# A change to a kernel

A Trainium2 kernel in raw Bass. Each change is traced through the code before it is run; then its result is given, and at the end why.

## The inputs

From the reference program:

~~~python
kernel_name = 'mk_conv_seq_d1_conv_nchw512_026e51'
_drawn_inputs = setup_inputs
def setup_inputs(seed: int = 0):
    np.random.seed(seed)
    _w = jnp.asarray
    def _rec_inputs():
        import jax
        import jax.numpy as jnp
        _gk = jax.random.key(seed)
        x = -0.000125 + 0.9999 * jax.random.normal(jax.random.fold_in(_gk, 1), (16, 512, 64, 64), jnp.float32)
        return x
    x = _rec_inputs()
    def _L0_conv_setup():
        import jax, jax.numpy as jnp
        import numpy as np
        B, C, H, W = (16, 512, 64, 64)
        CQ = C // 8
        NEG_INF = -1e+30
        key = jax.random.key(seed)
        ks = jax.random.split(key, 8)
        x = jax.random.normal(ks[0], (B, C, H, W), dtype=jnp.float32)
        Wq = jax.random.normal(ks[1], (CQ, C), dtype=jnp.float32) * 0.02
        bq = jnp.zeros((CQ,), dtype=jnp.float32)
        Wk = jax.random.normal(ks[2], (CQ, C), dtype=jnp.float32) * 0.02
        bk = jnp.zeros((CQ,), dtype=jnp.float32)
        Wv = jax.random.normal(ks[3], (C, C), dtype=jnp.float32) * 0.02
        bv = jnp.zeros((C,), dtype=jnp.float32)
        gamma = jnp.array([0.5], dtype=jnp.float32)
        return {'x': x, 'Wq': Wq, 'bq': bq, 'Wk': Wk, 'bk': bk, 'Wv': Wv, 'bv': bv, 'gamma': gamma}
    _L0_conv_all = _L0_conv_setup()
    _L0_conv_in = {k: v for k, v in _L0_conv_all.items() if k in ('Wq', 'bq', 'Wk', 'bk', 'Wv', 'bv', 'gamma', )}
    del _L0_conv_all
    return {
        "x": x,
        "L0_conv_Wq": _L0_conv_in["Wq"],
        "L0_conv_bq": _L0_conv_in["bq"],
        "L0_conv_Wk": _L0_conv_in["Wk"],
        "L0_conv_bk": _L0_conv_in["bk"],
        "L0_conv_Wv": _L0_conv_in["Wv"],
        "L0_conv_bv": _L0_conv_in["bv"],
        "L0_conv_gamma": _L0_conv_in["gamma"],
    }
def setup_inputs(seed=0):
    import zlib
    import numpy as np
    out = dict(_drawn_inputs(seed))
    spreads = {'L0_conv_bq': (0.0, 0.461), 'L0_conv_bk': (0.0, 0.8), 'L0_conv_bv': (0.0, 0.1)}
    factors = {}
    for name, (base, spread) in spreads.items():
        noise = np.random.default_rng([zlib.crc32(name.encode()), seed]).standard_normal(out[name].shape)
        drawn = base * np.exp(spread * noise) if base else spread * noise
        out[name] = jnp.asarray(drawn.astype(out[name].dtype))
    for name, factor in factors.items():
        out[name] = (out[name] * factor).astype(out[name].dtype)
    return out
~~~

## The kernel

This version passes the check below. Lines that stand in the diff are not repeated here, as marked.

~~~python
from contextlib import ExitStack
import concourse.bass as bass
from concourse import mybir
ALU = mybir.AluOpType
ACT = mybir.ActivationFunctionType
F32 = mybir.dt.float32
F32R = mybir.dt.float32r
F16 = mybir.dt.float16
I32 = mybir.dt.int32
AX_X = mybir.AxisListType.X
RMAX = bass.bass_isa.ReduceOp.max
P = 128
NEG_INF = -1e30
P_SCALE = 2.0 ** 12
V_EXP = 14
MANT = 1 << 23
def criss_cross(nc, x, wqk_t, bqk, wv_t, wv, bv, gamma, out):
    B, C, H, W = x.shape
    CH = C // P
    CQ = wqk_t.shape[1] // 2
    HALF = H // 2
    PIX = H * W
    assert CQ == 64 and H == W == 64 and C == CH * P and bqk.shape[0] == P
    UNITS = 8
    ROWS = HALF // UNITS
    SPLITS = HALF // 2
    GROUPS = HALF // 4
    SET = 8
    SETS = HALF // SET
    APPLY = [("row", 0)] + [("col", g) for g in range(SETS)] + [("row", g) for g in range(1, SETS)]
# ... lines 31 to 41 stand in the diff
    v_dram = nc.dram_tensor("v_dram", (H, PITCH, 2 * C), F16, kind="Internal").ap()
    with ExitStack() as ctx:
        def sb(name, shape, dt):
            return ctx.enter_context(nc.sbuf_tensor(name, shape, dt))
        def sem(name):
            return ctx.enter_context(nc.semaphore(name))
        xs = sb("xs", [P, CH, H, W], F32)
        wv_hi = sb("wv_hi", [P, CH, C], F32R)
        wv_lo = sb("wv_lo", [P, CH, C], F32R)
        wqk_hi = sb("wqk_hi", [P, CH, P], F32R)
        wqk_lo = sb("wqk_lo", [P, CH, P], F32R)
        split_lo = sb("split_lo", [P, 2, 2, CH, P], F32R)
        s_row = sb("s_row", [P, HALF, 64], F32)
        s_col = sb("s_col", [P, HALF, 64], F32)
        pt = sb("pt", [P, 2, 2, SET, P], F16)
        ident = sb("ident", [P, P], F32)
        own = sb("own", [P, 64], F32)
        neg_inf = sb("neg_inf", [P, 1], F32)
        zero = sb("zero", [P, 1], F32)
        tick = sb("tick", [P, 2], F32)
        bqk_sb = sb("bqk_sb", [P, 1], F32)
        gamma_sb = sb("gamma_sb", [P, 1], F32)
        bv_sb = sb("bv_sb", [P, CH], F32)
        gbv = sb("gbv", [P, CH], F32)
        gsc = sb("gsc", [P, 1], F32)
        l1 = sb("l1", [P, CH], F32)
        l1p = sb("l1p", [P, 1], F32)
        l1_all = sb("l1_all", [P, 1], F32)
        amax_u = sb("amax_u", [P, UNITS], F32)
        amax_p = sb("amax_p", [P, 1], F32)
        amax_all = sb("amax_all", [P, 1], F32)
        bound = sb("bound", [P, 1], F32)
        expo = sb("expo", [P, 1], I32)
        v_mul = sb("v_mul", [P, 1], F32)
        v_inv = sb("v_inv", [P, 1], F32)
        out_mul = sb("out_mul", [P, 1], F32)
        m_row = sb("m_row", [P, HALF], F32)
        m_col = sb("m_col", [P, HALF], F32)
        t_row = sb("t_row", [P, HALF], F32)
        mj_row = sb("mj_row", [P, HALF], F32)
        mj_col = sb("mj_col", [P, HALF], F32)
        r_row = sb("r_row", [P, HALF], F32)
        r_col = sb("r_col", [P, HALF], F32)
        def shared(*tensors):
            made = []
            for name, shape, dt in tensors[:-1]:
                with nc.sbuf_tensor(name, shape, dt) as t:
                    made.append(t)
# ... lines 90 to 96 stand in the diff
            pass
        v_low = sb("v_low", [P, HALF // 2, 2, C], F16)
        with nc.sbuf_tensor("wv_t_sb", [P, CH, C], F32) as wv_t_sb, \
                nc.sbuf_tensor("wv_sb", [P, CH, C], F32) as wv_sb, \
                nc.sbuf_tensor("wqk_sb", [P, CH, P], F32) as wqk_sb:
            pass
        with nc.sbuf_tensor("k_high", [P, PIX], F32R) as k_high, \
                nc.sbuf_tensor("k_low", [P, PIX], F32R) as k_low:
            pass
        v_high = sb("v_high", [P, HALF // 2, 2, C], F16)
        def v_tile(t):
            return v_low[:, t] if t < HALF // 2 else v_high[:, t - HALF // 2]
        ps = ctx.enter_context(nc.psum_tensor("ps", [P, 8, 512], F32))
        S_BANK, OUT_BANK, V_BANK, QK_BANK, PT_BANK = 0, 0, 4, 6, 4
        V_BANKS = 4
        w_loaded = sem("w_loaded")
        w_split = sem("w_split")
        consts = sem("consts")
        ident_zero = sem("ident_zero")
        ident_made = sem("ident_made")
        own_step = sem("own_step")
        l1_step = sem("l1_step")
        x_loaded = [sem(f"x_loaded{i}") for i in range(UNITS)]
        stored = [sem(f"stored{i}") for i in range(UNITS)]
        hi_split = sem("hi_split")
        lo_split = sem("lo_split")
        lo_split_pool = sem("lo_split_pool")
# ... lines 124 to 130 stand in the diff
        amax_step = sem("amax_step")
        amax_done = sem("amax_done")
        stat = sem("stat")
        scale_step = sem("scale_step")
        shifted = sem("shifted")
        exped = sem("exped")
        probs = sem("probs")
        v_mm = sem("v_mm")
        v_hi = sem("v_hi")
        v_lo = sem("v_lo")
        v_stored = sem("v_stored")
        col_loaded = [sem(f"col_loaded{i}") for i in range(RING)]
        biased = sem("biased")
        pt_mm = sem("pt_mm")
        pt_out = sem("pt_out")
        pt_hi = sem("pt_hi")
        pt_lo = sem("pt_lo")
        out_mm = sem("out_mm")
        added = sem("added")
        def ap(base, dims):
            return bass.AP(base.tensor, base.offset, [base.ap[0], *[list(d) for d in dims]])
        def x_rows(r, n):
# ... lines 153 to 162 stand in the diff
            return part[:, ROWS * P * i:ROWS * P * (i + 1)]
        def col_keys(t, part):
            return ap(part[:, t:t + 1], [(HALF, 2), (1, 2), (W, H)])
        def unit_pairs(t, b, i):
            chans = t[b].rearrange("(c p) h w -> p c h w", p=P)
            rows = [slice(a * HALF + ROWS * i, a * HALF + ROWS * (i + 1)) for a in range(2)]
            return [(chans[:, :, r, :].rearrange("p c h w -> p c (h w)"),
# ... lines 170 to 191 stand in the diff
        def sums_and_place(kind, t, sums):
            if kind == "row":
# ... lines 194 to 210 stand in the diff
            def load(b, i):
                for src, dst in unit_pairs(x, b, i):
                    sp.dma_start(dst, src).then_inc(x_loaded[i], 16)
            sp.dma_start(wqk_sb[:], wqk_t.rearrange("(c p) n -> p c n", p=P)).then_inc(w_loaded, 16)
            sp.dma_start(bqk_sb[:], bqk).then_inc(w_loaded, 16)
            sp.dma_start(gamma_sb[:], gamma).then_inc(w_loaded, 16)
            sp.dma_start(bv_sb[:], bv).then_inc(w_loaded, 16)
            load(0, 0)
            sp.dma_start(wv_t_sb[:], wv_t.rearrange("(c p) n -> p c n", p=P)).then_inc(w_loaded, 16)
            sp.dma_start(wv_sb[:], wv.rearrange("(c p) n -> p c n", p=P)).then_inc(w_loaded, 16)
            for i in range(1, UNITS):
                load(0, i)
            def image(b, following):
                for i in range(UNITS):
# ... lines 225 to 231 stand in the diff
                    for a in range(2):
                        sp.dma_start(v_dram[2 * t + a, 0:W, :],
# ... lines 234 to 239 stand in the diff
                    for a in range(2):
                        sp.dma_start(
                            v_ring[64 * a:64 * a + 64, n % RING].rearrange("p t s c -> p (t s c)"),
                            v_dram[:, a * HALF + 2 * n:a * HALF + 2 * n + 2, :].rearrange("h t c -> h (t c)"),
                        ).then_inc(col_loaded[n % RING], 16)
                for i in range(UNITS + LAG):
                    if i < UNITS:
                        sp.wait_ge(added, b * TILES + max(COL_TO, HALF + ROWS * (i + 1)))
                        for dst, src in unit_pairs(out, b, i):
                            sp.dma_start(dst, src).then_inc(stored[i], 16)
                    if i >= LAG and following:
                        sp.wait_ge(stored[i - LAG], b * 32 + 32)
                        load(b + 1, i - LAG)
            with sp.Fori(0, B - 1) as b:
                image(b, True)
            image(B - 1, False)
            for i in range(UNITS):
                sp.wait_ge(stored[i], 32 * B)
        @block.tensor
        def _(pe):
            pe.wait_ge(w_split, 4)
            pe.wait_ge(consts, 3)
            pe.wait_ge(ident_made, 1)
            def products(dst, chunks):
                for c, (lh, ll, rh, rl) in enumerate(chunks):
                    pe.matmul(dst, lh, rh, start=(c == 0), stop=False)
                    pe.matmul(dst, lh, rl, start=False, stop=False)
# ... lines 267 to 279 stand in the diff
                        pe.wait_ge(qk_lo, b * UNITS + UNITS - (V_BANKS - 1 - t))
                    last = products(ps[:, V_BANK + t % V_BANKS, :],
                                    [(hi[:, c], lo[:, c], wv_hi[:, c], wv_lo[:, c]) for c in range(CH)])
                    last.then_inc(v_mm, 1)
            with pe.Fori(0, B) as b:
                for s in range(SPLITS):
                    if s % 2 == 0 and s >= 4:
                        pe.wait_ge(qk_lo, b * UNITS + s // 2 - 1)
# ... lines 288 to 299 stand in the diff
                        t = 4 * (n % GROUPS) + k
                        dst = ps[:, S_BANK + 2 * (n % 2) + k // 2, 256 * (k % 2):256 * (k % 2) + 256]
                        pair = t - k % 2
                        if n < GROUPS:
                            queries = q_parts[:, P * t:P * t + P]
                            keys = [part[:, P * pair:P * pair + 2 * P] for part in (k_high, k_low)]
                        else:
                            queries = q_cols[:, t]
                            keys = [col_keys(pair, part) for part in (k_high, k_low)]
# ... lines 309 to 327 stand in the diff
                    pe.wait_ge(pt_hi, b * len(APPLY) + g + 1)
                    pe.wait_ge(pt_lo, b * len(APPLY) + g + 1)
                    for k in range(SET):
                        t, i = SET * n + k, SET * g + k
                        if i >= 4:
                            pe.wait_ge(added, b * TILES + i - 3)
                        if kind == "row":
                            v = v_tile(t)
                        else:
                            turn, place = divmod(t // 2, RING)
                            if t % 2 == 0:
                                pe.wait_ge(col_loaded[place], b * (HALF // 2 // RING * 32) + (turn + 1) * 32)
                            v = v_ring[:, place, t % 2]
                        for c in range(CH):
                            if kind == "row":
                                dst = ps[:, OUT_BANK + i % 4, P * c:P * c + P]
                            else:
                                dst = ap(ps[:, OUT_BANK + i % 4, 64 * c:64 * c + 1], [(256, 2), (1, 64)])
                            v_high_part, v_low_part = (v[:, part, P * c:P * c + P] for part in range(2))
                            p_high, p_low = (pt[:, g % 2, part, k] for part in range(2))
                            pe.matmul(dst, v_high_part, p_high, start=True, stop=False)
                            pe.matmul(dst, v_high_part, p_low, start=False, stop=False)
                            last = pe.matmul(dst, v_low_part, p_high, start=False, stop=True)
                        last.then_inc(out_mm, 1)
        @block.scalar
        def _(act):
            act.wait_ge(w_loaded, 16 * 6)
            act.activation(wqk_hi[:], wqk_sb[:], ACT.Copy).then_inc(w_split, 1)
            act.activation(wv_hi[:], wv_t_sb[:], ACT.Copy).then_inc(w_split, 1)
            act.wait_ge(w_split, 4)
# ... lines 358 to 368 stand in the diff
                for i in range(UNITS):
                    for s in (2 * i + AHEAD, 2 * i + AHEAD + 1):
                        if s < SPLITS + 2:
                            split(b, s)
                    act.wait_ge(qk_mm, b * SPLITS + 2 * i + 2)
                    for lo, part in ((0, q_parts), (64, k_high)):
# ... lines 375 to 382 stand in the diff
                    tile_step, half_step = (P, 64) if n < GROUPS else (64, P)
                    for a in range(2):
                        src = ap(ps[64 * a:64 * a + 64, S_BANK + 2 * (n % 2), half_step * a:half_step * a + 1],
                                 [(512, 2), (256 + tile_step, 2), (1, 64)])
                        t = 4 * (n % GROUPS)
# ... lines 388 to 403 stand in the diff
                        last.then_inc(biased, 1)
                    if j in (EXP_AT, EXP_AT + 1):
                        n = j - EXP_AT
# ... lines 407 to 423 stand in the diff
            dve.memset(pt[:], 0.0).then_inc(consts, 1)
            dve.memset(neg_inf[:], NEG_INF).then_inc(consts, 1)
            dve.wait_ge(w_loaded, 16 * 6)
            dve.wait_ge(w_split, 2)
            dve.tensor_tensor(wqk_lo[:], wqk_sb[:], wqk_hi[:].bitcast(F32), ALU.subtract).then_inc(w_split, 1)
            dve.tensor_tensor(wv_lo[:], wv_t_sb[:], wv_hi[:].bitcast(F32), ALU.subtract).then_inc(w_split, 1)
            dve.tensor_reduce(l1[:], wv_sb[:], AX_X, ALU.add, apply_absolute_value=True).then_inc(l1_step, 1)
            dve.wait_ge(l1_step, 1)
            dve.tensor_reduce(l1p[:], l1[:], AX_X, ALU.max).then_inc(l1_step, 1)
            dve.tensor_scalar(gbv[:], bv_sb[:], gamma_sb[:, 0:1], None, ALU.mult).then_inc(consts, 1)
            dve.tensor_scalar(gsc[:], gamma_sb[:], 1.0 / P_SCALE, None, ALU.mult).then_inc(l1_step, 1)
            dve.wait_ge(l1_step, 4)
            dve.wait_ge(own_step, 4)
            dve.wait_ge(consts, 3)
            def swap(dst, src):
                for q, r in ((0, 0), (1, 2), (2, 1), (3, 3)):
                    last = dve.transpose(dst[32 * r:32 * r + 32, :], src[32 * q:32 * q + 32, :])
                return last
            with dve.Fori(0, B) as b:
                def split_next(s):
                    if s < SPLITS and not by_pool(s):
# ... lines 445 to 450 stand in the diff
                    split_next(2 * i + AHEAD)
                    split_next(2 * i + AHEAD + 1)
                    dve.wait_ge(qk_hi, b * UNITS + i + 1)
                    for lo, dst, high in ((0, q_parts[64:128], q_parts[0:64]), (64, k_low[64:128], k_high[64:128])):
                        last = dve.scalar_tensor_tensor(
                            out=unit_pixels(dst, i), in0=ps[lo:lo + 64, QK_BANK + i % 2, :],
# ... lines 457 to 465 stand in the diff
                dve.tensor_scalar(bound[:], amax_all[:], l1_all[:, 0:1], 2.0 ** -90, ALU.mult,
                                  ALU.max).then_inc(scale_step, 1)
                dve.wait_ge(scale_step, b * 4 + 1)
                dve.tensor_scalar(expo[:], bound[:].bitcast(I32), 0x7F800000, None,
                                  ALU.bitwise_and).then_inc(scale_step, 1)
                dve.wait_ge(scale_step, b * 4 + 2)
                dve.tensor_scalar(v_inv[:].bitcast(I32), expo[:], float(-V_EXP * MANT), None, ALU.add)
                dve.tensor_scalar(v_mul[:].bitcast(I32), expo[:], -1.0, float((254 + V_EXP) * MANT), ALU.mult,
# ... lines 474 to 490 stand in the diff
                        swap(t_row, m_col).then_inc(stat, 1)
                        step(4)
                        dve.tensor_tensor(mj_row[:], m_row[:], t_row[:], ALU.max).then_inc(stat, 1)
# ... lines 494 to 501 stand in the diff
                        dve.tensor_reduce(m_row[:], s_row[:], AX_X, ALU.add)
                        dve.tensor_reduce(m_col[:], s_col[:], AX_X, ALU.add).then_inc(stat, 1)
                        step(7)
                        swap(t_row, m_col).then_inc(stat, 1)
                        step(8)
                        dve.tensor_tensor(mj_row[:], m_row[:], t_row[:], ALU.add).then_inc(stat, 1)
                        step(9)
                        dve.reciprocal(r_row[:], mj_row[:]).then_inc(stat, 1)
                        step(10)
                        dve.tensor_scalar(mj_row[:], r_row[:], P_SCALE, None, ALU.mult).then_inc(stat, 1)
                        step(11)
                        swap(mj_col, mj_row).then_inc(stat, 1)
                        step(12)
                    if j in (EXP_AT + 3, EXP_AT + 4):
                        s, r = ((s_row, mj_row), (s_col, mj_col))[j - EXP_AT - 3]
                        dve.tensor_tensor(s[:], s[:], over_line(r), ALU.mult).then_inc(probs, 1)
                dve.wait_ge(biased, b * UNITS + UNITS)
                dve.wait_ge(scale_step, b * 4 + 4)
                for g, (kind, n) in enumerate(APPLY):
                    for k in range(SET):
                        t, i = SET * n + k, SET * g + k
                        if i in (COL_FROM, COL_TO):
                            dve.wait_ge(added, b * TILES + i)
                        dve.wait_ge(out_mm, b * TILES + i + 1)
                        bank = ps[:, OUT_BANK + i % 4, :]
                        sums, place = sums_and_place(kind, t, bank)
                        dve.scalar_tensor_tensor(out=place, in0=sums, scalar=out_mul[:, 0:1], in1=place,
                                                 op0=ALU.mult, op1=ALU.add).then_inc(added, 1)
        @block.gpsimd
        def _(pool):
            pool.memset(ident[:], 0.0).then_inc(ident_zero, 1)
            pool.memset(zero[:], 0.0).then_inc(ident_zero, 1)
            pool.memset(own[:], 0.0).then_inc(ident_zero, 1)
            pool.wait_ge(ident_zero, 3)
            pool.affine_select(out=ident[:], in_=ident[:], compare_op=ALU.not_equal, fill=1.0, base=0,
                               pattern=[[-1, P]], channel_multiplier=1).then_inc(ident_made, 1)
            pool.wait_ge(ident_made, 1)
            for q in range(4):
                if q:
                    pool.wait_ge(own_step, q)
                part = own[32 * q:32 * q + 32, :]
                pool.affine_select(out=part, in_=part, compare_op=ALU.not_equal, fill=1.0, base=q % 2,
                                   pattern=[[-1, 64]], channel_multiplier=2).then_inc(own_step, 1)
            pool.wait_ge(own_step, 4)
            pool.wait_ge(l1_step, 2)
            pool.partition_all_reduce(l1_all[:], l1p[:], P, RMAX).then_inc(l1_step, 1)
            def wait(semaphore, value, n):
                pool.wait_ge(semaphore, value)
                pool.tensor_tensor(tick[:, n:n + 1], zero[:], zero[:], ALU.add)
            with pool.Fori(0, B) as b:
                def split_next(s):
                    if by_pool(s) and s < SPLITS + 2:
                        split_low(pool, b, s)
                for s in range(AHEAD):
                    split_next(s)
                for i in range(UNITS):
                    split_next(2 * i + AHEAD)
                    split_next(2 * i + AHEAD + 1)
                    pool.wait_ge(qk_lo, b * UNITS + i + 1)
                    for a in range(2):
                        src = ap(q_parts[:, ROWS * P * i + W * a:ROWS * P * i + W * a + 1],
                                 [(P, ROWS), (HALF, 2), (1, HALF)]).bitcast(F32)
                        dst = ap(q_cols[:, 0, HALF * a + ROWS * i:HALF * a + ROWS * i + 1],
# ... lines 565 to 583 stand in the diff
    import numpy as np
    import concourse.bacc as bacc
    from concourse.bass_utils import run_bass_kernel_spmd
    nc = bacc.Bacc("TRN2", target_bir_lowering=False, num_devices=1)
    wq, wk, wv = (np.asarray(w) for w in (L0_conv_Wq, L0_conv_Wk, L0_conv_Wv))
    given = {
        "x": np.asarray(x),
        "wqk_t": np.concatenate([wq.T, wk.T], axis=1),
        "bqk": np.concatenate([np.asarray(L0_conv_bq), np.asarray(L0_conv_bk)]).reshape(-1, 1),
        "wv_t": wv.T,
        "wv": wv,
        "bv": np.asarray(L0_conv_bv).reshape(-1, 128).T,
        "gamma": np.broadcast_to(np.asarray(L0_conv_gamma).reshape(1, 1), (128, 1)),
    }
    arrays = {f"{name}_dram": np.ascontiguousarray(a) for name, a in given.items()}
    args = [nc.dram_tensor(name, a.shape, mybir.dt.from_np(a.dtype), kind="ExternalInput").ap()
            for name, a in arrays.items()]
    shape, dtype = _OUT
    args.append(nc.dram_tensor("out_dram", shape, mybir.dt.from_np(np.dtype(dtype)), kind="ExternalOutput").ap())
    criss_cross(nc, *args)
    return run_bass_kernel_spmd(nc, [arrays], core_ids=[0]).results[0]["out_dram"]
~~~

## The check

Each version is built for the chip and then run in the instruction-level simulator with its race detector on. The run must end, and the outputs must be finite and agree with the reference within bounds. A version can fail by a data race, a semaphore race, a deadlock, NaN or inf, wrong values, a read of memory that it has not written, or a refusal by the build. The simulator fills memory that was never written with NaN and refuses most reads of bytes that still belong to an earlier tile.

## Change 1, to the kernel above

~~~diff
--- before.py
+++ after.py
@@ -31,11 +31,14 @@
     TILES = SET * len(APPLY)
     COL_FROM, COL_TO = 8, 8 + HALF
     LAG = 2
-    EXP_AT = 3
-    EARLY = 4
+    EXP_AT = 4
+    EARLY = 2
+    ALL_SPLITS = 2 * SPLITS - EARLY // 2
     QK_SLOTS = 4
     POOL_QK = (0, 4, 8, 12)
     AHEAD = 3
+    FIRST_SET_AT = 24
+    EARLY_AMAX = 3
     STATS = 12
     RING = 4
     PITCH = W + 2
@@ -90,7 +93,7 @@
             name, shape, dt = tensors[-1]
             return made + [sb(name, shape, dt)]
         pt_whole, split_hi = shared(("pt_whole", [P, 2, SET, 64], F32), ("split_hi", [P, 2, 2, CH, P], F32R))
-        q_parts, v_ring = shared(("q_parts", [P, PIX], F32R), ("v_ring", [P, RING, 2, 2, C], F16))
+        pt_first, q_parts, v_ring = shared(("pt_first", [P, SET, 64], F32), ("q_parts", [P, PIX], F32R), ("v_ring", [P, RING, 2, 2, C], F16))
         with nc.sbuf_tensor("q_cols", [P, HALF, P], F32R) as q_cols, \
                 nc.sbuf_tensor("more_hi", [P, 2, 2, CH, P], F32R) as more_hi, \
                 nc.sbuf_tensor("more_lo", [P, 2, 2, CH, P], F32R) as more_lo:
@@ -124,7 +127,7 @@
         qk_mm = sem("qk_mm")
         qk_hi = sem("qk_hi")
         qk_lo = sem("qk_lo")
-        k_copied = sem("k_copied")
+        k_copied = [sem(f"k_copied{i}") for i in range(UNITS)]
         q_turned = sem("q_turned")
         s_mm = sem("s_mm")
         s_out = sem("s_out")
@@ -153,10 +156,14 @@
             return ap(xs[:, 0, r, :], [(HALF * W, 2 * CH), (1, n * W)])
         def x_tiles(j):
             return ap(xs[:, 0, 2 * j, :], [(W, 2), (HALF * W, 2 * CH), (1, W)])
+        def rows_of(s):
+            return s if s < SPLITS else s - SPLITS + EARLY // 2
+        def split_for_v(t):
+            return 0 if t < EARLY else SPLITS + (t - EARLY) // 2
         def slot(part, s):
             if s < SPLITS and s % QK_SLOTS >= 2:
                 return {"hi": more_hi, "lo": more_lo}[part][:, s % 2]
-            return {"hi": split_hi, "lo": split_lo}[part][:, s % 2]
+            return {"hi": split_hi, "lo": split_lo}[part][:, rows_of(s) % 2]
         def by_row(split):
             return split.rearrange("p r c (a w) -> p r (c a) w", a=2)
         def unit_pixels(part, i):
@@ -170,22 +177,25 @@
                      xs[:, :, r, :].rearrange("p c h w -> p c (h w)")) for r in rows]
         def over_line(stats):
             return stats[:].unsqueeze(2).to_broadcast([P, HALF, 64])
+        def pt_bank(g):
+            return PT_BANK + g % 2 if g else S_BANK
         def transposed(g, a, k):
-            pairs = ps[64 * k:64 * k + 64, PT_BANK + g % 2, :].rearrange("p (i n) -> p i n", n=P)
+            pairs = ps[64 * k:64 * k + 64, pt_bank(g), :].rearrange("p (i n) -> p i n", n=P)
             return pairs[:, :, 64 * a:64 * a + 64]
         def placed(g, part, a, k):
             pairs = pt[64 * a:64 * a + 64, g % 2, part].rearrange("p (i k) n -> p i k n", k=2)
             return pairs[:, :, k, 64 * a:64 * a + 64]
-        def whole(g, a, k):
-            pairs = pt_whole[64 * a:64 * a + 64, g % 2].rearrange("p (i k) n -> p i k n", k=2)
-            return pairs[:, :, k]
+        def whole(g):
+            return pt_whole[:, g % 2] if g else pt_first[:]
+        def placed_whole(g, a, k):
+            return whole(g)[64 * a:64 * a + 64].rearrange("p (i k) n -> p i k n", k=2)[:, :, k]
         def by_pool(s):
             return s >= SPLITS or s in POOL_QK
-        DVE_SPLITS = sum(not by_pool(s) for s in range(2 * SPLITS))
+        DVE_SPLITS = sum(not by_pool(s) for s in range(ALL_SPLITS))
         def wait_lo_split(eng, b, s):
             if by_pool(s):
                 n = sum(by_pool(r) for r in range(s + 1))
-                eng.wait_ge(lo_split_pool, b * (2 * SPLITS - DVE_SPLITS) + n)
+                eng.wait_ge(lo_split_pool, b * (ALL_SPLITS - DVE_SPLITS) + n)
             else:
                 n = sum(not by_pool(r) for r in range(s + 1))
                 eng.wait_ge(lo_split, b * DVE_SPLITS + n)
@@ -194,17 +204,24 @@
                 return sums.rearrange("p (c n) -> p c n", n=W), x_rows(t, 1)
             return sums.rearrange("p (a n) -> p a n", a=2), ap(xs[:, 0, 0, t:t + 1], [(HALF, 2), (W, CH * H)])
         def split_low(eng, b, s):
-            eng.wait_ge(hi_split, b * 2 * SPLITS + s + 1)
+            eng.wait_ge(hi_split, b * ALL_SPLITS + s + 1)
             if s < SPLITS:
                 eng.wait_ge(x_loaded[s // 2], b * 32 + 32)
             slot_free(eng, b, s)
-            eng.tensor_tensor(by_row(slot("lo", s)), x_tiles(s % SPLITS), by_row(slot("hi", s)).bitcast(F32),
+            eng.tensor_tensor(by_row(slot("lo", s)), x_tiles(rows_of(s)), by_row(slot("hi", s)).bitcast(F32),
                               ALU.subtract).then_inc(lo_split_pool if by_pool(s) else lo_split, 1)
         def slot_free(eng, b, s):
-            if s >= SPLITS + 2:
-                eng.wait_ge(v_mm, b * HALF + 2 * (s - SPLITS - 2) + 2)
-            elif s >= QK_SLOTS:
+            if s < QK_SLOTS:
+                return
+            j = rows_of(s)
+            if s == QK_SLOTS:
+                eng.wait_ge(v_mm, b * HALF + EARLY)
+            elif s < SPLITS:
                 eng.wait_ge(qk_mm, b * SPLITS + s - QK_SLOTS + 1)
+            elif j <= 2:
+                eng.wait_ge(qk_mm, b * SPLITS + SPLITS - QK_SLOTS + j % 2 + 1)
+            else:
+                eng.wait_ge(v_mm, b * HALF + 2 * j - 2)
         block = ctx.enter_context(nc.Block())
         @block.sync
         def _(sp):
@@ -225,7 +242,7 @@
                     for part, made in ((k_high, qk_hi), (k_low, qk_lo)):
                         sp.wait_ge(made, b * UNITS + i + 1)
                         sp.dma_start(unit_pixels(part[0:64], i).bitcast(F32),
-                                     unit_pixels(part[64:128], i).bitcast(F32)).then_inc(k_copied, 16)
+                                     unit_pixels(part[64:128], i).bitcast(F32)).then_inc(k_copied[i], 16)
                 for t in range(HALF):
                     sp.wait_ge(v_hi, b * HALF + t + 1)
                     sp.wait_ge(v_lo, b * HALF + t + 1)
@@ -234,6 +251,7 @@
                                      v_tile(t)[64 * a:64 * a + 64].rearrange("p s c -> p (s c)")
                                      ).then_inc(v_stored, 16)
                 sp.wait_ge(v_stored, b * (HALF * 32) + HALF * 32)
+                sp.wait_ge(pt_lo, b * len(APPLY) + 1)
                 for n in range(HALF // 2):
                     if n >= RING:
                         sp.wait_ge(out_mm, b * TILES + COL_FROM + 2 * (n - RING) + 2)
@@ -267,13 +285,13 @@
                     last = pe.matmul(dst, ll, rh, start=False, stop=(c == CH - 1))
                 return last
             def split_ready(b, s):
-                pe.wait_ge(hi_split, b * 2 * SPLITS + s + 1)
+                pe.wait_ge(hi_split, b * ALL_SPLITS + s + 1)
                 wait_lo_split(pe, b, s)
             def v_tiles(b, start, end):
                 for t in range(start, end):
-                    hi, lo = (slot(part, SPLITS + t // 2)[:, t % 2] for part in ("hi", "lo"))
+                    hi, lo = (slot(part, split_for_v(t))[:, t % 2] for part in ("hi", "lo"))
                     if t % 2 == 0:
-                        split_ready(b, SPLITS + t // 2)
+                        split_ready(b, split_for_v(t))
                     if t >= V_BANKS:
                         pe.wait_ge(v_lo, b * HALF + t - V_BANKS + 1)
                     elif t >= V_BANKS - 2:
@@ -288,12 +306,16 @@
                     split_ready(b, s)
                     dst = ps[:, QK_BANK + s // 2 % 2, 256 * (s % 2):256 * (s % 2) + 256]
                     hi, lo = slot("hi", s), slot("lo", s)
-                    products(dst, [(wqk_hi[:, c], wqk_lo[:, c], hi[:, :, c], lo[:, :, c]) for c in range(CH)]).then_inc(qk_mm, 1)
-                v_tiles(b, 0, EARLY)
-                pe.wait_ge(qk_lo, b * UNITS + UNITS)
-                pe.wait_ge(k_copied, b * (32 * UNITS) + 32 * UNITS)
-                pe.wait_ge(q_turned, b * UNITS + UNITS)
+                    products(dst, [(wqk_hi[:, c], wqk_lo[:, c], hi[:, :, c], lo[:, :, c])
+                                   for c in range(CH)]).then_inc(qk_mm, 1)
+                    if s == 0:
+                        v_tiles(b, 0, EARLY)
                 for n in range(2 * GROUPS):
+                    if n < GROUPS:
+                        pe.wait_ge(qk_lo, b * UNITS + n + 1)
+                        pe.wait_ge(k_copied[n], b * 32 + 32)
+                    elif n == GROUPS:
+                        pe.wait_ge(q_turned, b * UNITS + UNITS)
                     if n >= 2:
                         pe.wait_ge(s_out, b * 2 * GROUPS + n - 1)
                     for k in range(4):
@@ -309,19 +331,21 @@
                         pe.matmul(dst, queries, keys[0], start=True, stop=False)
                         last = pe.matmul(dst, queries, keys[1], start=False, stop=True)
                     last.then_inc(s_mm, 1)
-                v_tiles(b, EARLY, HALF)
                 def transposes(g):
                     kind, n = APPLY[g]
                     src = s_row if kind == "row" else s_col
-                    if g < 2:
-                        pe.wait_ge(v_lo, b * HALF + HALF - V_BANKS + g + 1)
+                    if g in (1, 2):
+                        pe.wait_ge(v_lo, b * HALF + HALF - V_BANKS + g % 2 + 1)
                     for k in range(SET // 2):
                         t = SET * n + 2 * k
-                        last = pe.transpose(ps[:, PT_BANK + g % 2, P * k:P * k + P],
+                        last = pe.transpose(ps[:, pt_bank(g), P * k:P * k + P],
                                             src[:, t:t + 2, :].rearrange("p k u -> p (k u)"), ident[:])
                     last.then_inc(pt_mm, 1)
+                v_tiles(b, EARLY, FIRST_SET_AT)
+                pe.wait_ge(probs, b * 2 + 1)
+                transposes(0)
+                v_tiles(b, FIRST_SET_AT, HALF)
                 pe.wait_ge(probs, b * 2 + 2)
-                transposes(0)
                 for g, (kind, n) in enumerate(APPLY):
                     if g + 1 < len(APPLY):
                         transposes(g + 1)
@@ -358,11 +382,10 @@
             act.wait_ge(l1_step, 1)
             act.wait_ge(consts, 3)
             def split(b, s):
-                j = s % SPLITS
-                if s < SPLITS and j % 2 == 0:
-                    act.wait_ge(x_loaded[j // 2], b * 32 + 32)
+                if s < SPLITS and s % 2 == 0:
+                    act.wait_ge(x_loaded[s // 2], b * 32 + 32)
                 slot_free(act, b, s)
-                act.activation(by_row(slot("hi", s)), x_tiles(j), ACT.Copy).then_inc(hi_split, 1)
+                act.activation(by_row(slot("hi", s)), x_tiles(rows_of(s)), ACT.Copy).then_inc(hi_split, 1)
             with act.Fori(0, B) as b:
                 for s in range(AHEAD):
                     split(b, s)
@@ -375,8 +398,6 @@
                         last = act.activation(unit_pixels(part[lo:lo + 64], i), ps[lo:lo + 64, QK_BANK + i % 2, :],
                                               ACT.Identity, bias=bqk_sb[lo:lo + 64, :])
                     last.then_inc(qk_hi, 1)
-                for j in range(2, EARLY):
-                    split(b, SPLITS + j)
                 for n in range(2 * GROUPS):
                     act.wait_ge(s_mm, b * 2 * GROUPS + n + 1)
                     dst = s_row if n < GROUPS else s_col
@@ -388,16 +409,29 @@
                         last = act.activation(
                             dst[64 * a:64 * a + 64, t:t + 4, :].rearrange("p (i k) u -> p i k u", i=2), src, ACT.Copy)
                     last.then_inc(s_out, 1)
+                def probabilities_out(g):
+                    act.wait_ge(pt_mm, b * len(APPLY) + g + 1)
+                    if g >= 2:
+                        act.wait_ge(out_mm, b * TILES + SET * (g - 1))
+                        act.wait_ge(pt_lo, b * len(APPLY) + g - 1)
+                    for semaphore, dst in ((pt_hi, lambda a, k: placed(g, 0, a, k)),
+                                           (pt_out, lambda a, k: placed_whole(g, a, k))):
+                        for k in range(2):
+                            for a in range(2):
+                                last = act.activation(dst(a, k), transposed(g, a, k), ACT.Copy)
+                        last.then_inc(semaphore, 1)
                 act.wait_ge(scale_step, b * 4 + 3)
                 for j in range(SPLITS):
                     for t in (2 * j, 2 * j + 1):
                         act.wait_ge(v_mm, b * HALF + t + 1)
                         act.activation(v_tile(t)[:, 0, :], ps[:, V_BANK + t % V_BANKS, :], ACT.Copy,
                                        scale=v_mul[:, 0:1]).then_inc(v_hi, 1)
-                    if EARLY <= j + 2 < SPLITS:
-                        split(b, SPLITS + j + 2)
+                    if 1 <= j < SPLITS - 2:
+                        split(b, split_for_v(2 * j + 4))
+                    if 2 * j == FIRST_SET_AT:
+                        probabilities_out(0)
                     if j % 2 == 1:
-                        wait_lo_split(act, b, SPLITS + j)
+                        wait_lo_split(act, b, split_for_v(2 * j))
                         for c in range(CH):
                             place = ap(xs[:, c, ROWS * (j // 2), :], [(HALF * W, 2), (1, ROWS * W)])
                             last = act.activation(place, place, ACT.Identity, bias=gbv[:, c:c + 1])
@@ -407,17 +441,8 @@
                         act.wait_ge(shifted, b * 2 + n + 1)
                         s = (s_row, s_col)[n]
                         act.activation(s[:], s[:], ACT.Exp).then_inc(exped, 1)
-                for g in range(len(APPLY)):
-                    act.wait_ge(pt_mm, b * len(APPLY) + g + 1)
-                    if g >= 2:
-                        act.wait_ge(out_mm, b * TILES + SET * (g - 1))
-                        act.wait_ge(pt_lo, b * len(APPLY) + g - 1)
-                    for semaphore, dst in ((pt_hi, lambda a, k: placed(g, 0, a, k)),
-                                           (pt_out, lambda a, k: whole(g, a, k))):
-                        for k in range(2):
-                            for a in range(2):
-                                last = act.activation(dst(a, k), transposed(g, a, k), ACT.Copy)
-                        last.then_inc(semaphore, 1)
+                for g in range(1, len(APPLY)):
+                    probabilities_out(g)
                 act.wait_ge(pt_lo, b * len(APPLY) + len(APPLY))
         @block.vector
         def _(dve):
@@ -445,6 +470,10 @@
                         split_low(dve, b, s)
                 def step(n):
                     dve.wait_ge(stat, b * STATS + n)
+                def amax_of_unit(i):
+                    dve.wait_ge(x_loaded[i], b * 32 + 32)
+                    dve.tensor_reduce(amax_u[:, i:i + 1], x_rows(ROWS * i, ROWS), mybir.AxisListType.XY, ALU.max,
+                                      apply_absolute_value=True).then_inc(amax_step, 1)
                 for s in range(AHEAD):
                     split_next(s)
                 for i in range(UNITS):
@@ -457,9 +486,10 @@
                             scalar=bqk_sb[lo:lo + 64, :], in1=unit_pixels(high, i).bitcast(F32),
                             op0=ALU.add, op1=ALU.subtract)
                     last.then_inc(qk_lo, 1)
-                for i in range(UNITS):
-                    dve.tensor_reduce(amax_u[:, i:i + 1], x_rows(ROWS * i, ROWS), mybir.AxisListType.XY, ALU.max,
-                                      apply_absolute_value=True).then_inc(amax_step, 1)
+                    if i < EARLY_AMAX:
+                        amax_of_unit(i)
+                for i in range(EARLY_AMAX, UNITS):
+                    amax_of_unit(i)
                 dve.wait_ge(amax_step, b * (UNITS + 1) + UNITS)
                 dve.tensor_reduce(amax_p[:], amax_u[:], AX_X, ALU.max).then_inc(amax_step, 1)
                 dve.wait_ge(amax_done, b + 1)
@@ -474,17 +504,20 @@
                                   ALU.add).then_inc(scale_step, 1)
                 dve.wait_ge(scale_step, b * 4 + 3)
                 dve.tensor_scalar(out_mul[:], v_inv[:], gsc[:, 0:1], None, ALU.mult).then_inc(scale_step, 1)
+                dve.wait_ge(s_out, b * 2 * GROUPS + GROUPS)
+                dve.tensor_reduce(m_row[:], s_row[:], AX_X, ALU.max).then_inc(stat, 1)
                 for j in range(SPLITS):
                     for t in (2 * j, 2 * j + 1):
+                        if t == 0:
+                            dve.wait_ge(s_out, b * 2 * GROUPS + 2 * GROUPS)
                         dve.wait_ge(v_hi, b * HALF + t + 1)
                         dve.scalar_tensor_tensor(out=v_tile(t)[:, 1, :], in0=ps[:, V_BANK + t % V_BANKS, :],
                                                  scalar=v_mul[:, 0:1], in1=v_tile(t)[:, 0, :], op0=ALU.mult,
                                                  op1=ALU.subtract).then_inc(v_lo, 1)
                     if j == 0:
-                        dve.wait_ge(s_out, b * 2 * GROUPS + 2 * GROUPS)
-                        dve.tensor_reduce(m_row[:], s_row[:], AX_X, ALU.max).then_inc(stat, 1)
                         dve.copy_predicated(s_col[:], ap(own[:], [(0, HALF), (1, 64)]).bitcast(I32),
                                             ap(neg_inf[:], [(0, HALF), (0, 64)])).then_inc(stat, 1)
+                    if j == 1:
                         step(2)
                         dve.tensor_reduce(m_col[:], s_col[:], AX_X, ALU.max).then_inc(stat, 1)
                         step(3)
@@ -494,8 +527,8 @@
                         step(5)
                         swap(mj_col, mj_row).then_inc(stat, 1)
                         step(6)
-                    if j in (1, 2):
-                        s, m = ((s_row, mj_row), (s_col, mj_col))[j - 1]
+                    if j in (2, 3):
+                        s, m = ((s_row, mj_row), (s_col, mj_col))[j - 2]
                         dve.tensor_tensor(s[:], s[:], over_line(m), ALU.subtract).then_inc(shifted, 1)
                     if j == EXP_AT + 2:
                         dve.wait_ge(exped, b * 2 + 2)
@@ -565,19 +598,19 @@
                                  [(1, ROWS), (64, 2), (P, HALF)])
                         last = pool.tensor_tensor(dst, src, ap(zero[:], [(0, ROWS), (0, 2), (0, HALF)]), ALU.add)
                     last.then_inc(q_turned, 1)
-                for j in range(2, EARLY):
-                    split_low(pool, b, SPLITS + j)
                 wait(amax_step, b * (UNITS + 1) + UNITS + 1, 0)
                 pool.partition_all_reduce(amax_all[:], amax_p[:], P, RMAX).then_inc(amax_done, 1)
-                for j in range(EARLY, SPLITS):
-                    split_low(pool, b, SPLITS + j)
+                for s in range(SPLITS + 2, ALL_SPLITS):
+                    split_low(pool, b, s)
                 for g in range(len(APPLY)):
+                    if g == 0:
+                        pool.wait_ge(lo_split_pool, (b + 1) * (ALL_SPLITS - DVE_SPLITS))
                     pool.wait_ge(pt_hi, b * len(APPLY) + g + 1)
                     pool.wait_ge(pt_out, b * len(APPLY) + g + 1)
                     for a in range(2):
                         half = slice(64 * a, 64 * a + 64)
                         high, low = (pt[half, g % 2, part, :, half] for part in range(2))
-                        last = pool.tensor_tensor(low, pt_whole[half, g % 2], high, ALU.subtract)
+                        last = pool.tensor_tensor(low, whole(g)[half], high, ALU.subtract)
                     last.then_inc(pt_lo, 1)
 _OUT = ((16, 512, 64, 64), "float32")
 def kernel(x, L0_conv_Wq, L0_conv_bq, L0_conv_Wk, L0_conv_bk, L0_conv_Wv, L0_conv_bv, L0_conv_gamma):
~~~

### Trace

1. Hunks in order.
 - Constants: `EXP_AT=4`, `EARLY=2`, `ALL_SPLITS=2*16-1=31`, `FIRST_SET_AT=24`, `EARLY_AMAX=3`.
 - `pt_first` (2 KiB) joins the `q_parts`/`v_ring` address (16 KiB).
 - `k_copied` becomes eight semaphores.
 - `rows_of`, `split_for_v`, `slot`, `pt_bank`, `whole` and `placed_whole` are new or altered; set 0 moves to bank 0 and `pt_first`.
 - `slot_free` and the split counts change.
 - SP: per-unit `k_copied`, and a new `pt_lo` wait before the `v_ring` loads.
 - PE: value tiles 0 and 1 after product 0, per-unit score waits, `transposes(0)` between tiles 23 and 24.
 - ACT: splits 18..30 inside the value loop, `probabilities_out(0)` at j=12.
 - DVE: early maxima, earlier `m_row`, statistics one trip later.
 - Pool: splits 18..30 after the all-reduce, and a self wait before set 0.

2. Split numbering. `rows_of(16)=1`, `rows_of(30)=15`. `split_for_v(0..1)=0`, of 2 it is 16, of 31 it is 30. Split 16 holds x rows 2,3, which are tiles 2,3. Split 30 holds rows 30,31. ACT emits 0..2, then 2i+3 and 2i+4 below 18, giving 3..17. In the value loop, j=1 gives `split_for_v(6)=18` and j=13 gives `split_for_v(30)=30`. That is 31 `hi_split` increments, matching `b * ALL_SPLITS`. Pool makes 0,4,8,12,16,17 and 18..30, 19 in all; DVE makes 12. The sum is 31, so the counts agree.

3. Is a slot overwritten while still read? Split 4 reuses `split[0]`, which value tiles 0,1 also read. `eng.wait_ge(v_mm, b * HALF + EARLY)` waits for 2 tiles, and product 0 precedes them on PE. The Trainium skill's TensorE page says matmuls complete in program order.
 - Split 5 waits `qk_mm` 2.
 - Split 16 has j=1: slot 1, last used by split 13, wait 16-4+1+1=14. Right.
 - Split 17 has j=2: slot 0, last used by split 12, wait 13. Right.
 - Split 18 (j=3) follows 16 in slot 1, tiles 2,3, and waits `v_mm` 4.
 - Split 30 (j=15) follows rows_of 13, tiles 26,27, and waits 28. Right.
 - Splits 0..3 of the next image wait on nothing in `slot_free`. ACT has passed all 32 `v_mm` waits and `pt_lo` 8 by then, and the low parts wait on the new `hi_split`. Closed.

4. Does the early wait on split 4 deadlock? ACT blocks there before evacuating unit 0. PE needs split 0 high and low, both from the first three, and issues tiles 0,1 immediately after product 0. Tiles below 2 meet no bank wait in `v_tiles`. No cycle.

5. Are banks 4 and 5 free at that point? Their last use is `transposes(6)` and `transposes(7)`. PE waited `pt_lo` for set 7, and Pool issues that only after `pt_out` for set 7, ACT's last read of the bank. Tiles 2,3 use banks 6,7 and wait `qk_lo` 7 and 8. Tiles 0,1 stay in banks 4,5 until ACT's value loop, and tile 4 waits `v_lo` 1. Closed.

6. Scores per unit. Group n reads pixels 512n..512n+511 of `q_parts` and the keys, exactly unit n. `qk_lo` n+1 orders ACT's high parts too, because DVE waited `qk_hi`. Two copies give `k_copied[n]` 32 per image. For n=8 onward every unit was already waited for, and `q_turned` 8 covers `q_cols`. Banks 0..3 of the previous image's outputs were read by DVE before its first new `qk_lo`. Good.

7. `transposes(0)` into bank 0. `probs` 1 follows `exped`, which ACT makes after all 16 `s_out`, so scores in bank 0 have been evacuated. Output tile 0 overwrites bank 0 only after `pt_hi` and `pt_lo` of set 0, and `pt_lo` follows `pt_out`. Set 0 is row set 0, so it reads only `s_row`, whose multiply is `probs` 1. `transposes(1)` uses bank 5 and waits 32-4+1+1=30, tile 29 in bank 5. `transposes(2)` uses bank 4 and waits 29, tile 28 in bank 4. Set 3 reuses bank 5 after `pt_lo` of set 1 in the earlier trip. No collision.

8. `pt_first` over `q_parts` and `v_ring`. ACT writes it at j=12, after waiting `s_mm` 16. That implies the row-score reads and, through `q_turned`, Pool's reads are done. The four activations cover both halves and k=0,1, so all 8x64 words exist before Pool reads `whole(0)`. The first `v_ring` load waits `sp.wait_ge(pt_lo, b * len(APPLY) + 1)`. Is that increment also good for Pool's a=0 half? The Trainium skill's GPSIMD page says a core starts the next instruction once it finishes its own share; the a=1 instruction's completion needs all eight cores, idle ones sending a dummy request, so each core has passed a=0. The previous image's `v_ring` readers precede this image's PE work. Closed.

9. `pt_whole` over `split_hi` slot 0. Set 1 is written after the value loop. At j=15 ACT waited low split `split_for_v(30)=30` and `v_mm` 32, so Pool and PE are finished there. Set 2 is the same, with `pt_lo` 1 besides. `pt[:,0]` at j=12 was last read by set 6 of the previous image, before this image's `v_mm`. Fine.

10. Bias added in place. j=1 touches rows 0..3 and waits split 16, the last Pool reader of rows 2,3; the count also includes split 0. j=3 waits split 18, rows 6,7. j=15 waits 30. ACT made the matching high splits earlier, and DVE's maxima and low splits precede `scale_step` 3.

11. Progress through the value phase.
 - DVE waits `s_out` 16 before tile 0; PE's scores need nothing from it there.
 - DVE shifts at j=2,3; ACT exponentiates at j=4,5. ACT at j=5 needs `v_mm` 12, and tile 11 needs `v_lo` 8, given by DVE at j=3 ahead of the second shift.
 - DVE waits `exped` 2 at j=6 and gives `probs` 1 at j=7, needing 16 value tiles; PE issues up to 23 before it waits for `probs` 1.
 - ACT at j=12 needs `v_mm` 26, after `transposes(0)`.
 - Pool's all-reduce now precedes split 18, while ACT's split 18 also follows `scale_step` 3.
 - Pool's self wait is (b+1)*19, the full count.
 No cycle.

12. Statistics. `m_row` makes `stat` 1 after `s_out` 8; `copy_predicated` makes 2 after `s_out` 16. `step(2)` at j=1 precedes `m_col`, and later steps keep numbers 3..12. `amax_step` remains 8+1 per image, each unit behind its own `x_loaded`. The operand shapes [64,8,64] agree for Pool, and no GPSIMD operand is in PSUM.

13. Reuse of `more_*` and `q_cols` by `v_low`: ACT's first value write follows `s_mm` 16, hence all products and column scores. `v_high` over the keys is covered by all eight `k_copied` waits. Space does not grow, since `pt_first` fits below 16 KiB.

14. No fault remains. The riskiest new access is `pt_first` in the storage that `v_ring` takes next, closed by SP's `pt_lo` wait; next is split 4 against early tiles 0,1, closed by the `v_mm` wait. Forecast: the version passes, the residual risk being an ordering in the lines left out.

Verdict before the run: it passes the check (chance of passing: 86 in 100).

### Result

The version passed the check.

## Why change 1 passed

A near version failed with a data race:

~~~text
RaceCondition: Serialization hazard (Pool instruction with Q7 core 4 reading SBUF partitions 64-79 then Pool instruction with Q7 core 0 reading SBUF partitions 64-79): the earlier instruction is Pool instruction #55 and engine Pool is only synchronized with Pool instructions through #53 when the current instruction issues; two Q7 cores both reading, or both writing, the same 16 SBUF partitions at the same time can corrupt data and hang the Pool engine (seen on trn2 hardware). Make the Pool engine wait for the earlier instruction's completion before it issues the current one.
Earlier instruction:
[cut]
~~~

From that version to this one:

~~~diff
--- before.py
+++ after.py
@@ -604,4 +604,6 @@
                     split_low(pool, b, s)
                 for g in range(len(APPLY)):
+                    if g == 0:
+                        pool.wait_ge(lo_split_pool, (b + 1) * (ALL_SPLITS - DVE_SPLITS))
                     pool.wait_ge(pt_hi, b * len(APPLY) + g + 1)
                     pool.wait_ge(pt_out, b * len(APPLY) + g + 1)
~~~

The weak point is Pool's passage from `split_low` to the subtraction of set 0. The splits are full-height operands starting at partition 0, so core 4 handles partitions 64-79. Set 0's `a=1` operands start at partition 64, so core 0 handles them. The deciding rule comes from the message: two Q7 cores must not both read, or both write, the same 16 partitions at once.

Before the change, ACT ran `wait_lo_split` for split 31 at j=15 ahead of set 0, so `pt_hi` carried Pool's own completions. Now `probabilities_out(0)` runs at j=12, when ACT's last such wait (j=11) covered split 26. Pool issues set 0 after split 30, whose `slot_free` wait on `v_mm` 28 vouches only through split 28. Splits 29 and 30 are unordered. "through #53" against "#55" fits split 28 and split 30, though the pairing is likely only, because the message is cut.

`pool.wait_ge(lo_split_pool, (b + 1) * (ALL_SPLITS - DVE_SPLITS))` asks for all 19 Pool splits per image, including 29 and 30. It is the only difference from the failing version. Later sets are covered too: ACT's j=15 wait reaches split 30 before it makes set 1's `pt_hi`. The chip was not run.

The trace in hindsight. The forecast was right. The nearest to the deciding place is step 11, which recounted the self wait as "(b+1)*19, the full count", but used it only to rule out a cycle. No step asked whether cores of split 29 or 30 could still be working when the operand starting at partition 64 was issued. Step 8 treated the Q7 cores only between the two halves of set 0, for the `v_ring` load. Step 14 ranked `pt_first` and split 4 as the riskiest places and missed this one. The pass settles, for the simulator, the doubts closed in steps 3 to 9 about slots, banks and shared storage, and the residual doubt about left-out lines in step 14.

To carry over. When a change moves a Pool instruction with a different start partition ahead of another engine's wait on Pool's earlier work, check that some wait still covers the completion of every preceding Pool instruction on those partitions.
